# A change to a kernel

A Trainium2 kernel in raw Bass for eight cores. Each change is traced through the code before it is run; then its result is given, and at the end why.

## The inputs

From the reference program:

~~~python
kernel_name = 'mk_hybrid_d1_jaxref_r8_d0d799'
~~~

The reference program's inputs, by name, type and shape, before any split over the cores:

~~~text
L0_attn_a_x: float32 [4, 512, 256]
L0_attn_a_Wq_sem: float32 [128, 256]
L0_attn_a_Wk_sem: float32 [128, 256]
L0_attn_a_Wq_geo: float32 [128, 256]
L0_attn_a_Wk_geo: float32 [128, 256]
L0_attn_a_Wv: float32 [256, 256]
L0_attn_a_Wo: float32 [256, 256]
L0_attn_b_Wqg: float32 [256, 3072]
L0_attn_b_Wkv: float32 [256, 3072]
L0_attn_b_Wo: float32 [2048, 256]
L0_attn_b_ls_iaw: float32 [16]
L0_attn_b_ls_hws: float32 [16]
L0_ffn_w1: float32 [704, 256]
L0_ffn_w2: float32 [704, 256]
L0_ffn_w3: float32 [256, 704]
~~~

## The kernel

This version passes the check below. Parts that the changes do not touch are left out, as marked.

~~~python
from contextlib import ExitStack
import concourse.bass as bass
from concourse import mybir
F32 = mybir.dt.float32
F32R = mybir.dt.float32r
BF16 = mybir.dt.bfloat16
ALU = mybir.AluOpType
ACT = mybir.ActivationFunctionType
AX = mybir.AxisListType
P = 128
B, S, DM = 4, 512, 256
H = 16
NCORES = 8
HALVES = NCORES // B
OWN = S // HALVES
TB, TO = S // P, OWN // P
KD = DM // P
DH = 16
NG, GH = 4, 4
HALF = DH // 2
MROWS = 2
PIECE = 2
KROWS = 3 * DH
PIECES = H // PIECE
MASKED = -1e30
DK, DV = 64, 128
NPAIR = H // 2
PW = 2 * (DK + 2 * DV)
KC, VC, GC = 0, 2 * DK, 2 * DK + 2 * DV
QW = 2 * 2 * DK
FF = 704
NF = -(-FF // P)
FP = NF * P
LN_EPS, Q_EPS, NORM_EPS = 1e-5, 1e-8, 1e-12
def program(nc, x, consts, own, wqk, wv, wo_a, w12, w3, wb, wq, ls, out):
    ctx = ExitStack()
    with ctx:
        def sb(name, shape, dt=F32):
            return ctx.enter_context(nc.sbuf_tensor(name, shape, dt))
        def sem(name):
            return ctx.enter_context(nc.semaphore(name))
# ... lines 42 to 52 left out
        ident = sb("ident", [P, P])[:, :]
# ... lines 54 to 58 left out
        zero = sb("zero", [P, 1])
# ... lines 60 to 72 left out
        total = sb("total", [P, 3])
        thr = sb("thr", [P, 3, 3])
        mx = sb("mx", [P, PIECE * TB])
        m2 = sb("m2", [P, MROWS * PIECE * TB], F32R)
        mT = sb("mT", [MROWS * PIECE * TB, P])
        rden = sb("rden", [P, TB, GH])
        region = ExitStack()
        def sa(name, shape, dt=F32):
            return region.enter_context(nc.sbuf_tensor(name, shape, dt))
# ... lines 82 to 86 left out
        U = sa("U", [P, 2 * GH * 1280])
        PT = U[:, :].rearrange("p (b g c) -> p b g c", b=2, g=GH)
        wqk_raw, wv_raw, woa_raw = U[:, 0:1536], U[:, 1536:2048], U[:, 2048:2560]
        trig = U[:, 2560:3584].rearrange("p (i t) -> p i t", i=2)
        rot = U[:, 3584:5632].rearrange("p (u y t) -> p u y t", u=2, y=2)
        parts = U[:, 5632:9728].rearrange("p (g a t) -> p g a t", g=NG, a=2)
        vg = sa("vg", [P, TB, H, 2 * DH])
        OTs = sa("OTs", [P, 2, S])
        att = sa("att", [P, TB, DM])
        qs = sa("qs", [P, NG, GH, S], F32R)
        ks = sa("ks", [P, NG, GH, S], F32R)
        region.close()
        w_raw = [sb(f"w_raw{i}", [P, KD * PW + 2 * DM]) for i in range(2)]
        qw_raw = sb("qw_raw", [P, KD * QW])
# ... lines 101 to 126 left out
        bias = [sb(f"bias{i}", [P, TB, 2]) for i in range(2)]
# ... lines 128 to 138 left out
        psum = ctx.enter_context(nc.psum_tensor("psum", [P, 8 * 512], F32))
        bank = [psum[:, i * 512:(i + 1) * 512] for i in range(8)]
        x_in = [sem(f"x_in{h}") for h in range(2)]
        (ident_in, mask_in, ones_in, trig_in, wv_in, woa_in, ls_in, y_out) = (sem(n) for n in (
            "ident_in", "mask_in", "ones_in", "trig_in", "wv_in", "woa_in", "ls_in", "y_out"))
        wqk_in = [sem(f"wqk_in{k}") for k in range(KD)]
        ffn_in = [sem(f"ffn_in{w}") for w in range(3)]
        (half_set, warm_set, mask_zero, bf_const, qs_zero, trig_one, ks_warm, wq_zero, wa_hi, wa_lo) = (sem(n) for n in (
            "half_set", "warm_set", "mask_zero", "bf_const", "qs_zero", "trig_one", "ks_warm", "wq_zero", "wa_hi", "wa_lo"))
        wq_hi = [sem(f"wq_hi{k}") for k in range(KD)]
        wq_lo = [sem(f"wq_lo{k}") for k in range(KD)]
        (as_done, as_tot, tot_out, thr_set, below_set, wq_set) = (sem(n) for n in (
            "as_done", "as_tot", "tot_out", "thr_set", "below_set", "wq_set"))
        (ln_stats, ln_mv, ln_eps, ln_rstd, ln_xn, ln_tp, ln_hi, ln_lo) = (sem(n) for n in (
            "ln_stats", "ln_mv", "ln_eps", "ln_rstd", "ln_xn", "ln_tp", "ln_hi", "ln_lo"))
        (pj_mm, pj_t, pj_rot, pj_hi, pj_lo, v_mm, v_out, vg_pad, ks_ones) = (sem(n) for n in (
            "pj_mm", "pj_t", "pj_rot", "pj_hi", "pj_lo", "v_mm", "v_out", "vg_pad", "ks_ones"))
        stack_in = [sem(f"stack_in{g}") for g in range(NG)]
        (p1_mm, p1_red, m_split, m_tr, m_copied) = (sem(n) for n in (
            "p1_mm", "p1_red", "m_split", "m_tr", "m_copied"))
        m_in = [sem(f"m_in{q}") for q in range(PIECES)]
        wb_in = [sem(f"wb_in{i}") for i in range(2)]
        (p2_mm, p2_exp, pv_mm, ot_copied, ot_tr, den_inv, att_set, at_tr, at_hi, at_lo, oa_mm, x_a) = (sem(n) for n in (
            "p2_mm", "p2_exp", "pv_mm", "ot_copied", "ot_tr", "den_inv", "att_set", "at_tr", "at_hi", "at_lo", "oa_mm", "x_a"))
# ... lines 163 to 183 left out
        P2_AT = [0, 512, 1024, 896]
        OT_BANK, TR_BANK = 3, 7
        V_BANKS, OUT_BANKS = [2, 3], [4, 5]
        PJ_BANKS = ((2, 3), (4, 5), (6, 7), (0, 1))
        STEPS = NG * GH
        LAG = 4
        STACKED = 6 * 16
        PLAIN, SWAPPED = 0, 1
        def of_groups(w, k, kind, y):
            tiles = w[:, k * 1024:(k + 1) * 1024].rearrange("p (g i s y c) -> p g i s y c", g=NG, i=2, s=2, y=2)
            return tiles[:, :, kind, :, y, :]
        def wqk_of(k, m):
            return wqk_raw[:, k * 768:(k + 1) * 768].rearrange("p (s m g c) -> p m g s c", s=2, m=3, g=NG)[:, m]
        WQK = ((PLAIN, 0, 0), (PLAIN, 1, 1), (SWAPPED, 1, 2))
        DOWN_BANKS = [4, 7]
        V_AT, XB, YB, ZB = 0, 2, 3, 4
        SIM_BANKS = [5, 6]
        def out_bank(n):
            return ZB if n < H - 1 else XB
        AGG_BANKS = [7, 5]
        KSS_BANK, KSS_AT = 5, OWN
        NSS_BANK, NSS_AT = 7, OWN
        LN_TILES = (TB, TB, TB, TO)
        LN_BEFORE = (0, TB, 2 * TB, 3 * TB, 3 * TB + TO)
        OWN_BANK = 7
        LN_BANKS = ((0, 1), (5, 6), (5, 6), (5, 6))
        FFN_TOK = (S, OWN)
        def ln_rows(u):
            return xres if u < 3 else res
# ... lines 213 to 216 left out
            return range(n * h, n * (h + 1)), slice(n * P * h, n * P * (h + 1)), LN_BEFORE[u] + n * (h + 1)
        def wcols(w, k, c, n):
            return w[:, k * PW + c:k * PW + c + n]
        def stack_row(eng, g, s, slot, a):
            eng.dma_start((qs, ks)[s][slot * DH:(slot + 1) * DH, g, :, :].rearrange("p h t -> p (h t)").bitcast(F32),
                          parts[64 * s:64 * (s + 1), g, a]).then_inc(stack_in[g], 16)
        @block.sync
        def _(sp):
            for h in range(2):
                tiles = ln_half(0, h)[0]
                sp.dma_start(xres[:, tiles.start:tiles.stop, :],
                             x.rearrange("(t p) c -> p t c", p=P)[:, tiles.start:tiles.stop, :]).then_inc(x_in[h], 16)
            sp.dma_start(ident, consts[:, 0:P]).then_inc(ident_in, 16)
            for k in range(KD):
                sp.dma_start(wqk_raw[:, k * 768:(k + 1) * 768], wqk[k * P:(k + 1) * P, :]).then_inc(wqk_in[k], 16)
            sp.wait_ge(trig_one, 1)
            for r in (32, 96):
                sp.dma_start(trig[r:r + 32], consts[r:r + 32, 3 * P:3 * P + 2 * S].rearrange("p (i c) -> p i c", i=2)).then_inc(trig_in, 16)
            sp.dma_start(ones, consts[:, 2 * P:3 * P]).then_inc(ones_in, 16)
            sp.dma_start(wv_raw.rearrange("p (k c) -> p k c", k=KD),
                         wv.rearrange("(k p) c -> p k c", p=P)).then_inc(wv_in, 16)
            sp.wait_ge(mask_zero, 1)
            sp.dma_start(maskrow[:, S - P:S], consts[:, P:2 * P]).then_inc(mask_in, 16)
            sp.dma_start(woa_raw.rearrange("p (k c) -> p k c", k=KD),
                         wo_a.rearrange("(k p) c -> p k c", p=P)).then_inc(woa_in, 16)
            sp.wait_ge(ks_warm, 1)
            sp.wait_ge(ks_ones, 1)
            sp.wait_ge(qs_zero, 2)
            sp.dma_start(w12_raw[:, 0], w12[0].rearrange("(k p) f -> p k f", p=P)).then_inc(ffn_in[0], 16)
            sp.dma_start(w12_raw[:, 1], w12[1].rearrange("(k p) f -> p k f", p=P)).then_inc(ffn_in[1], 16)
            for g in range(NG):
                sp.wait_ge(pj_hi, g + 1)
                for s, slot in ((0, 0), (1, 1), (0, 2), (1, 0)):
                    stack_row(sp, g, s, slot, 0)
                sp.wait_ge(pj_lo, g + 1)
                for s, slot in ((0, 1), (1, 2)):
                    stack_row(sp, g, s, slot, 1)
            sp.dma_start(w3_raw, w3.rearrange("(f p) c -> p f c", p=P)).then_inc(ffn_in[2], 16)
            sp.dma_start(ls_sb[:, :, :], ls).then_inc(ls_in, 16)
            sp.dma_start(own_sb[:, :], own).then_inc(ls_in, 16)
            sp.dma_start(headsum[:, :], consts[:, 3 * P + 2 * S:3 * P + 2 * S + 2]).then_inc(ls_in, 16)
            sp.wait_ge(wq_set, 2)
            for p in range(NPAIR):
                if p == 1:
                    sp.wait_ge(wq_set, 3)
                if p >= 2:
                    sp.wait_ge(w_hi_set, 2 * (p - 1))
                    sp.wait_ge(w_lo_set, 4 * (p - 1))
                sp.dma_start(w_raw[p % 2][:, :], wb[p]).then_inc(wb_in[p % 2], 16)
                if p % 2 == 0:
                    if p:
                        sp.wait_ge(qw_hi_set, p // 2)
                        sp.wait_ge(qw_lo_set, p // 2)
                    else:
                        sp.wait_ge(wq_set, 3)
                    sp.dma_start(qw_raw[:, :], wq[p // 2]).then_inc(qw_in, 16)
            for t in range(TO):
                sp.wait_ge(x_f, 2 + t + 1)
                sp.dma_start(out[t * P:(t + 1) * P, :], res[:, t, :]).then_inc(y_out, 16)
            sp.wait_ge(y_out, TO * 16)
        @block.gpsimd
        def _(pool):
# ... lines 279 to 283 left out
            for k in range(KD):
                pool.memset(of_groups(big_hi, k, SWAPPED, 0).bitcast(F32), 0.0).then_inc(wq_zero, 1)
                pool.memset(of_groups(big_lo, k, SWAPPED, 0).bitcast(F32), 0.0).then_inc(wq_zero, 1)
            pool.memset(ks[:, 2:NG, :, :].bitcast(F32), 1.0).then_inc(ks_ones, 1)
            pool.wait_ge(half_set, 3)
            def ln_rstd_of(u):
                for h in range(2):
                    tiles, _, done = ln_half(u, h)
                    at = slice(tiles.start, tiles.stop)
                    pool.wait_ge(ln_mv, done)
                    pool.tensor_tensor(varied[:, at], mv[:, at, 1], eps[:, at], ALU.add).then_inc(ln_eps, 1)
                    pool.wait_ge(ln_eps, 2 * u + h + 1)
                    pool.tensor_tensor(rstd[:, at], varied[:, at], expo[:, at], ALU.pow).then_inc(ln_rstd, 1)
            ln_rstd_of(0)
            for i, (kind, y, m) in enumerate(WQK):
                pool.wait_ge(wq_hi[0], i + 1)
                pool.tensor_tensor(of_groups(big_lo, 0, kind, y), wqk_of(0, m), of_groups(big_hi, 0, kind, y).bitcast(F32),
                                   ALU.subtract).then_inc(wq_lo[0], 1)
# ... lines 302 to 314 left out
            pool.tensor_scalar(thr[:, 1, :], thr[:, 0, :], 0.5, None, ALU.mult).then_inc(thr_set, 1)
            pool.tensor_scalar(thr[:, 2, :], thr[:, 0, :], -0.5, None, ALU.mult).then_inc(thr_set, 1)
            pool.wait_ge(ls_in, 3 * 16)
            pool.wait_ge(ident_in, 16)
            for i in range(HALVES):
                pool.tensor_scalar(own_ident[:, i, :], ident, own_sb[:, i:i + 1], None, ALU.mult).then_inc(ident_set, 1)
            ln_rstd_of(1)
# ... lines 322 to 395 left out
        @block.scalar
        def _(act):
            act.preload_act_table(ACT.Exp)
            act.wait_ge(warm_set, 2)
            for i in range(2):
                act.activation(qs[:, 2 * i:2 * i + 2].rearrange("p k h t -> p (k h t)"), zero[:, :].broadcast_to([P, 2 * GH * S]),
                               ACT.Copy).then_inc(qs_zero, 1)
            act.wait_ge(wqk_in[0], 16)
            for kind, y, m in WQK:
                act.activation(of_groups(big_hi, 0, kind, y), wqk_of(0, m), ACT.Copy).then_inc(wq_hi[0], 1)
# ... lines 406 to 421 left out
            def sum_weights(w):
                act.wait_ge(ffn_in[w], 16)
                act.activation(quantized[w], raw[w], ACT.Abs, accum_out=asum[:, w:w + 1]).then_inc(as_done, 1)
            act.wait_ge(woa_in, 16)
            act.activation(woa_hi[:, :, :].rearrange("p k c -> p (k c)"), woa_raw, ACT.Copy).then_inc(wa_hi, 1)
            for g in range(NG):
                act.wait_ge(pj_rot, g + 1)
                act.activation(parts[:, g, 0].bitcast(F32R), rot[:, g % 2, 1], ACT.Copy).then_inc(pj_hi, 1)
                if g in (1, 2):
                    sum_weights(g - 1)
            def values_copied(i):
                act.wait_ge(v_mm, i + 1)
                act.activation(vg[:, 2 * i:2 * i + 2, :, 0:DH], bank[V_BANKS[i]].rearrange("p (t h d) -> p t h d", t=2, d=DH),
                               ACT.Copy).then_inc(v_out, 1)
            act.wait_ge(vg_pad, 2)
            values_copied(0)
            def max_out(q):
                k, g = divmod(PIECE * q, GH)
                act.wait_ge(m_tr, q + 1)
                if q >= 1:
                    act.wait_ge(m_in[q - 1], 16)
                act.activation(mT[:, :], bank[TR_BANK][0:MROWS * PIECE * TB, 0:P], ACT.Copy).then_inc(m_copied, 1)
                act.wait_ge(m_copied, q + 1)
                act.wait_ge(p1_red, 3 * PIECE * (q + 1))
                act.dma_start(qs[KROWS:KROWS + MROWS, k, g:g + PIECE, :].rearrange("p h t -> p (h t)").bitcast(F32),
                              mT[:, :]).then_inc(m_in[q], 16)
            def exps(u):
                k, g = divmod(u, GH)
                for j in range(3):
                    act.wait_ge(p2_mm, 3 * u + j + 1)
                    if g == 0 and j == 0:
                        if k >= 2:
                            act.wait_ge(pv_mm, k - 1)
                        elif k == 1:
                            for q in range(NG):
                                act.wait_ge(stack_in[q], STACKED)
                        else:
                            act.wait_ge(wa_lo, 2)
                            act.wait_ge(wq_lo[0], 3)
                            act.wait_ge(wq_lo[1], 3)
                            act.wait_ge(pj_lo, 4)
                    n = (512, 512, 256)[j]
                    act.activation(PT[:, k % 2, g, 512 * j:512 * j + n], bank[P2_BANKS[j][0]][:, 0:n], ACT.Exp,
                                   scale=float(DH) ** -0.5).then_inc(p2_exp, 1)
# ... lines 466 to 470 left out
            def attended_high(c):
                act.wait_ge(at_tr, c + 1)
                act.activation(xT_hi[:, c, :], bank[TR_BANK], ACT.Copy).then_inc(at_hi, 1)
            max_out(0)
            values_copied(1)
            for u in range(STEPS):
                exps(u)
                if u == 8:
                    sum_weights(2)
                if u == 12:
                    act.wait_ge(as_tot, 1)
                    act.activation(total[:, :], bank[4][:, 0:3], ACT.Copy).then_inc(tot_out, 1)
# ... lines 483 to 609 left out
        def _(dve):
# ... lines 611 to 633 left out
                                      hi[:, :, tokens].bitcast(F32), ALU.subtract).then_inc(ln_lo, 1)
            dve.memset(xT_lo[:, 0, :].bitcast(F32), 0.0).then_inc(warm_set, 1)
            dve.memset(zero[:, :], 0.0).then_inc(warm_set, 1)
            dve.memset(ks[:, 0:2, :, :].bitcast(F32), 1.0).then_inc(ks_warm, 1)
            for h in range(2):
                dve.wait_ge(x_in[h], 16)
                ln_stat(0, h)
# ... lines 641 to 644 left out
                dve.tensor_tensor(of_groups(big_lo, 1, kind, y), wqk_of(1, m), of_groups(big_hi, 1, kind, y).bitcast(F32),
                                  ALU.subtract).then_inc(wq_lo[1], 1)
            dve.wait_ge(trig_in, 2 * 16)
            for g in range(NG):
                plain, swapped = (bank[i] for i in PJ_BANKS[g])
                dve.wait_ge(pj_mm, 2 * g + 1)
                dve.tensor_tensor(rot[:, g % 2, 0], plain, trig[:, 0], ALU.mult).then_inc(pj_t, 1)
                dve.wait_ge(pj_mm, 2 * g + 2)
                dve.tensor_tensor(rot[:, g % 2, 1], swapped, trig[:, 1], ALU.mult).then_inc(pj_t, 1)
                dve.wait_ge(pj_t, 2 * g + 2)
                dve.tensor_tensor(rot[:, g % 2, 1], rot[:, g % 2, 1], rot[:, g % 2, 0], ALU.add).then_inc(pj_rot, 1)
                dve.wait_ge(pj_hi, g + 1)
                dve.tensor_tensor(parts[:, g, 1].bitcast(F32R), rot[:, g % 2, 1], parts[:, g, 0], ALU.subtract).then_inc(pj_lo, 1)
            def ternary(w):
                if w == 0:
                    dve.wait_ge(thr_set, 3)
# ... lines 661 to 676 left out
                        c += w
                    last.then_inc(p1_red, 1)
            def split_max(q):
                n = PIECE * TB
                dve.wait_ge(p1_red, 3 * PIECE * (q + 1))
                if q >= 1:
                    dve.wait_ge(m_tr, q)
                dve.tensor_tensor(m2[:, 0:n], zero[:, :].broadcast_to([P, n]), mx[:, :], ALU.subtract).then_inc(m_split, 1)
                dve.wait_ge(m_split, 2 * q + 1)
                dve.scalar_tensor_tensor(m2[:, n:2 * n], mx[:, :], -1.0, m2[:, 0:n].bitcast(F32), ALU.mult, ALU.subtract).then_inc(m_split, 1)
            def normalise(k):
                ot = bank[TR_BANK].rearrange("p (t g c) -> p t g c", t=TB, g=GH)
                dve.wait_ge(ot_tr, k + 1)
                if k >= 1:
                    dve.wait_ge(att_set, k)
                dve.reciprocal(rden[:, :, :], ot[:, :, :, DH:DH + 1].rearrange("p t g o -> p t (g o)")).then_inc(den_inv, 1)
                dve.wait_ge(den_inv, k + 1)
                dve.tensor_tensor(att[:, :, k * GH * DH:(k + 1) * GH * DH].rearrange("p t (g d) -> p t g d", g=GH), ot[:, :, :, 0:DH],
                                  rden[:, :, :].rearrange("p t (g o) -> p t g o", o=1).broadcast_to([P, TB, GH, DH]),
                                  ALU.mult).then_inc(att_set, 1)
            def attended_low(c):
                dve.wait_ge(at_hi, c + 1)
                dve.tensor_tensor(xT_lo[:, c, :], bank[TR_BANK], xT_hi[:, c, :].bitcast(F32), ALU.subtract).then_inc(at_lo, 1)
            dve.wait_ge(mask_in, 16)
            for n in range(STEPS):
                row_max(n)
                if n % PIECE == PIECE - 1:
                    split_max(n // PIECE)
                if n == 11:
                    normalise(0)
            normalise(1)
            ternary(0)
# ... lines 709 to 924 left out
        def _(pe):
# ... lines 926 to 936 left out
            def split_product(to, left, right):
                for i, (a, b) in enumerate(((0, 0), (0, 1), (1, 0))):
                    for k in range(KD):
                        last = pe.matmul(to, left(k)[a], right(k)[b], start=(i == 0 and k == 0), stop=(i == 2 and k == KD - 1))
                return last
# ... lines 942 to 946 left out
                    pe.matmul(bank[to], woa_hi[:, 0, 0:P], woa_hi[:, :, :].rearrange("p k c -> p (k c)"), start=True, stop=True)
            def warm_ones(n):
                for _ in range(n):
                    pe.matmul(bank[TR_BANK], ks[:, 0, 0, 0:P], ks[:, 0, 0, :], start=True, stop=True)
            pe.wait_ge(ks_warm, 1)
            pe.wait_ge(ident_in, 16)
            for h in range(2):
                ln_transpose_half(0, h)
                warm_ones(2 + 6 * h)
            def project_parts(g):
                def tile(kind, products):
                    to = bank[PJ_BANKS[g][kind]]
                    for i in products:
                        w, xt = ((big_hi, xT_hi), (big_hi, xT_lo), (big_lo, xT_hi))[i]
                        for k in range(KD):
                            c = k * 1024 + g * 256 + kind * P
                            last = pe.matmul(to, w[:, c:c + P], xt[:, k, :], start=(i == 0 and k == 0), stop=(i == 2 and k == KD - 1))
                    return last
                if g == 0:
                    pe.wait_ge(wq_zero, 2 * KD)
                    pe.wait_ge(ln_hi, 2)
                    for k in range(KD):
                        pe.wait_ge(wq_hi[k], 3)
                    tile(PLAIN, (0,))
                    tile(SWAPPED, (0,))
                    pe.wait_ge(ln_lo, 2)
                    tile(PLAIN, (1,))
                    tile(SWAPPED, (1,))
                    for k in range(KD):
                        pe.wait_ge(wq_lo[k], 3)
                    tile(PLAIN, (2,)).then_inc(pj_mm, 1)
                    tile(SWAPPED, (2,)).then_inc(pj_mm, 1)
                else:
                    tile(PLAIN, (0, 1, 2)).then_inc(pj_mm, 1)
                    tile(SWAPPED, (0, 1, 2)).then_inc(pj_mm, 1)
            for g in range(NG):
                project_parts(g)
            def project_tokens(i):
                if i == 0:
                    pe.wait_ge(pj_t, 2)
                    pe.wait_ge(wa_lo, 1)
                for t in (2 * i, 2 * i + 1):
                    last = split_product(bank[V_BANKS[i]][:, (t % 2) * DM:(t % 2 + 1) * DM],
                                         lambda k: (xT_hi[:, k, t * P:(t + 1) * P], xT_lo[:, k, t * P:(t + 1) * P]),
                                         lambda k: (wv_hi[:, k, :], wv_lo[:, k, :]))
                last.then_inc(v_mm, 1)
            project_tokens(0)
            def scores1(n):
                k, g = divmod(n, GH)
                if g == 0:
                    pe.wait_ge(stack_in[k], STACKED)
                if n == 0:
                    pe.wait_ge(pj_t, 6)
                for j, (to, its) in enumerate(P1_BANKS):
                    if n:
                        pe.wait_ge(p1_red, 3 * n + j - 2)
                    to, c = bank[to], 0
                    for it in its:
                        last = pe.matmul(to[:, c:c + (it + 1) * P], qs[:, k, g, it * P:(it + 1) * P],
                                         ks[:, k, g, 0:(it + 1) * P], start=True, stop=True)
                        c += (it + 1) * P
                    last.then_inc(p1_mm, 1)
            def scores2(u):
                k, g = divmod(u, GH)
                if u % PIECE == 0:
                    pe.wait_ge(m_in[u // PIECE], 16)
                    if u == 0:
                        pe.wait_ge(bf_const, 2)
                        pe.wait_ge(v_out, 1)
                        pe.wait_ge(pj_t, 2 * NG)
                for j, (to, jts) in enumerate(P2_BANKS):
                    if u:
                        pe.wait_ge(p2_exp, 3 * u + j - 2)
                    to, c = bank[to], 0
                    for jt in jts:
                        w = S - jt * P
                        pe.matmul(to[:, c:c + w], ks[:, k, g, jt * P:(jt + 1) * P], qs[:, k, g, jt * P:S],
                                  start=(c == 0), stop=False, skip_group_check=True)
                        c += w
                    n = len(jts)
                    diagonals = to[:, 0:P] if n == 1 else to.rearrange("p (b c) -> p b c", c=P)[:, 0:4:3, :]
                    pe.matmul(diagonals, mask_b[:, :], ident_b[:, :] if n == 1 else ident_b[:, :].rearrange(
                        "p (o c) -> p o c", o=1).broadcast_to([P, 2, P]), start=False, stop=True,
                              skip_group_check=True).then_inc(p2_mm, 1)
# ... lines 1031 to 1044 left out
            def transpose_max(q):
                pe.wait_ge(m_split, 2 * q + 2)
                if q == 0:
                    pe.wait_ge(pj_t, 6)
                else:
                    pe.wait_ge(m_copied, q)
                if q >= 5:
                    pe.wait_ge(att_set, 1 if q < 7 else 2)
                pe.transpose(bank[TR_BANK][0:MROWS * PIECE * TB, 0:P], m2[:, :].bitcast(F32), ident).then_inc(m_tr, 1)
            def transpose_values(k):
                pe.wait_ge(ot_copied, k + 1)
                pe.wait_ge(m_copied, (5, 7, 8, 8)[k])
                if k >= 1:
                    pe.wait_ge(att_set, k)
                if k >= 2:
                    pe.wait_ge(at_lo, k // 2)
                for t in range(TB):
                    last = pe.transpose(bank[TR_BANK][:, t * P:(t + 1) * P], OTs[:, k % 2, t * P:(t + 1) * P], ident)
                last.then_inc(ot_tr, 1)
            def transpose_attended(c):
                pe.wait_ge(att_set, 2 * c + 2)
                for t in range(TB):
                    last = pe.transpose(bank[TR_BANK][:, t * P:(t + 1) * P], att[:, t, c * P:(c + 1) * P], ident)
                last.then_inc(at_tr, 1)
            for n in range(STEPS + LAG + 2):
                if n in (12, 16, 20):
                    transpose_values(n // GH - 3)
                if n < STEPS:
                    scores1(n)
                if n == 3:
                    project_tokens(1)
                if n == STEPS:
                    pe.wait_ge(as_done, 3)
                    pe.wait_ge(p1_red, 3 * STEPS)
                    pe.matmul(bank[4][:, 0:3], ones, asum[:, :], start=True, stop=True).then_inc(as_tot, 1)
                if 0 <= n - LAG < STEPS:
                    scores2(n - LAG)
                if n >= 2 and n % 2 == 0 and n // 2 <= PIECES:
                    transpose_max(n // 2 - 1)
                if n >= 8 and n % GH == 0:
                    values(n // GH - 2, 0)
# ... lines 1086 to 1337 left out
def kernel(**inputs):
# ... lines 1339 to 1343 left out
    args = {k: nc.dram_tensor("in_" + k, v.shape, mybir.dt.from_np(v.dtype), kind="ExternalInput").ap() for k, v in cores[0].items()}
    out = nc.dram_tensor("out_x", (OWN, DM), F32, kind="ExternalOutput").ap()
# ... lines 1346 to 1349 left out
~~~

## The check

Each version is built for the chip and then run in the instruction-level simulator with its race detector on. The run must end, and the outputs must be finite and agree with the reference within bounds. A version can fail by a data race, a semaphore race, a deadlock, NaN or inf, wrong values, a read of memory that it has not written, or a refusal by the build. The simulator fills memory that was never written with NaN and refuses most reads of bytes that still belong to an earlier tile.

## Change 1, to the kernel above

~~~diff
--- before.py
+++ after.py
@@ -20,7 +20,7 @@
 HALF = DH // 2
 MROWS = 2
 PIECE = 2
-KROWS = 3 * DH
+KROWS = 6 * DH
 PIECES = H // PIECE
 MASKED = -1e30
 DK, DV = 64, 128
@@ -73,8 +73,8 @@
         total = sb("total", [P, 3])
         thr = sb("thr", [P, 3, 3])
         mx = sb("mx", [P, PIECE * TB])
-        m2 = sb("m2", [P, MROWS * PIECE * TB], F32R)
-        mT = sb("mT", [MROWS * PIECE * TB, P])
+        ident_r = sb("ident_r", [P, P], F32R)
+        kones = sb("kones", [P, PIECE])
         rden = sb("rden", [P, TB, GH])
         region = ExitStack()
         def sa(name, shape, dt=F32):
@@ -89,12 +89,15 @@
         wqk_raw, wv_raw, woa_raw = U[:, 0:1536], U[:, 1536:2048], U[:, 2048:2560]
         trig = U[:, 2560:3584].rearrange("p (i t) -> p i t", i=2)
         rot = U[:, 3584:5632].rearrange("p (u y t) -> p u y t", u=2, y=2)
-        parts = U[:, 5632:9728].rearrange("p (g a t) -> p g a t", g=NG, a=2)
         vg = sa("vg", [P, TB, H, 2 * DH])
         OTs = sa("OTs", [P, 2, S])
         att = sa("att", [P, TB, DM])
-        qs = sa("qs", [P, NG, GH, S], F32R)
-        ks = sa("ks", [P, NG, GH, S], F32R)
+        qs = sa("qs", [P, PIECES, S], F32R)
+        ks = sa("ks", [P, H, S], F32R)
+        sel = sa("sel", [P, 2, 6, P], F32R)
+        sel_q, sel_k = sel[:, :, 0:2, :], sel[:, :, 2:6, :]
+        m2 = sa("m2", [P, TB, P], F32R)
+        parts = sa("parts", [P, 3, 2, S], F32R)
         region.close()
         w_raw = [sb(f"w_raw{i}", [P, KD * PW + 2 * DM]) for i in range(2)]
         qw_raw = sb("qw_raw", [P, KD * QW])
@@ -143,20 +146,20 @@
             "ident_in", "mask_in", "ones_in", "trig_in", "wv_in", "woa_in", "ls_in", "y_out"))
         wqk_in = [sem(f"wqk_in{k}") for k in range(KD)]
         ffn_in = [sem(f"ffn_in{w}") for w in range(3)]
-        (half_set, warm_set, mask_zero, bf_const, qs_zero, trig_one, ks_warm, wq_zero, wa_hi, wa_lo) = (sem(n) for n in (
-            "half_set", "warm_set", "mask_zero", "bf_const", "qs_zero", "trig_one", "ks_warm", "wq_zero", "wa_hi", "wa_lo"))
+        (half_set, warm_set, mask_zero, bf_const, m2_zero, trig_one, warm_one, wq_zero, wa_hi, wa_lo) = (sem(n) for n in (
+            "half_set", "warm_set", "mask_zero", "bf_const", "m2_zero", "trig_one", "warm_one", "wq_zero", "wa_hi", "wa_lo"))
+        (sel_zero, sel_set, sel_mm, sel_act, sel_dve) = (sem(n) for n in (
+            "sel_zero", "sel_set", "sel_mm", "sel_act", "sel_dve"))
         wq_hi = [sem(f"wq_hi{k}") for k in range(KD)]
         wq_lo = [sem(f"wq_lo{k}") for k in range(KD)]
         (as_done, as_tot, tot_out, thr_set, below_set, wq_set) = (sem(n) for n in (
             "as_done", "as_tot", "tot_out", "thr_set", "below_set", "wq_set"))
         (ln_stats, ln_mv, ln_eps, ln_rstd, ln_xn, ln_tp, ln_hi, ln_lo) = (sem(n) for n in (
             "ln_stats", "ln_mv", "ln_eps", "ln_rstd", "ln_xn", "ln_tp", "ln_hi", "ln_lo"))
-        (pj_mm, pj_t, pj_rot, pj_hi, pj_lo, v_mm, v_out, vg_pad, ks_ones) = (sem(n) for n in (
-            "pj_mm", "pj_t", "pj_rot", "pj_hi", "pj_lo", "v_mm", "v_out", "vg_pad", "ks_ones"))
-        stack_in = [sem(f"stack_in{g}") for g in range(NG)]
+        (pj_mm, pj_t, pj_rot, pj_hi, pj_lo, v_mm, v_out, vg_pad) = (sem(n) for n in (
+            "pj_mm", "pj_t", "pj_rot", "pj_hi", "pj_lo", "v_mm", "v_out", "vg_pad"))
         (p1_mm, p1_red, m_split, m_tr, m_copied) = (sem(n) for n in (
             "p1_mm", "p1_red", "m_split", "m_tr", "m_copied"))
-        m_in = [sem(f"m_in{q}") for q in range(PIECES)]
         wb_in = [sem(f"wb_in{i}") for i in range(2)]
         (p2_mm, p2_exp, pv_mm, ot_copied, ot_tr, den_inv, att_set, at_tr, at_hi, at_lo, oa_mm, x_a) = (sem(n) for n in (
             "p2_mm", "p2_exp", "pv_mm", "ot_copied", "ot_tr", "den_inv", "att_set", "at_tr", "at_hi", "at_lo", "oa_mm", "x_a"))
@@ -184,10 +187,12 @@
         P2_AT = [0, 512, 1024, 896]
         OT_BANK, TR_BANK = 3, 7
         V_BANKS, OUT_BANKS = [2, 3], [4, 5]
-        PJ_BANKS = ((2, 3), (4, 5), (6, 7), (0, 1))
+        PJ_BANKS = ((2, 3), (4, 5), (6, 7), (2, 3))
+        TILES = 6
+        SEL_BANKS = ((0, 1, 2, 3, 0, 1), (0, 1, 7, 0, 1, 7), (0, 1, 7, 0, 1, 7), (0, 1, 3, 0, 1, 3))
+        SEL_ON_DVE = 5
         STEPS = NG * GH
         LAG = 4
-        STACKED = 6 * 16
         PLAIN, SWAPPED = 0, 1
         def of_groups(w, k, kind, y):
             tiles = w[:, k * 1024:(k + 1) * 1024].rearrange("p (g i s y c) -> p g i s y c", g=NG, i=2, s=2, y=2)
@@ -217,9 +222,11 @@
             return range(n * h, n * (h + 1)), slice(n * P * h, n * P * (h + 1)), LN_BEFORE[u] + n * (h + 1)
         def wcols(w, k, c, n):
             return w[:, k * PW + c:k * PW + c + n]
-        def stack_row(eng, g, s, slot, a):
-            eng.dma_start((qs, ks)[s][slot * DH:(slot + 1) * DH, g, :, :].rearrange("p h t -> p (h t)").bitcast(F32),
-                          parts[64 * s:64 * (s + 1), g, a]).then_inc(stack_in[g], 16)
+        def stacked(n, eng):
+            g, i = divmod(n, TILES)
+            eng.wait_ge(sel_act, g * (TILES - 1) + min(i, SEL_ON_DVE))
+            if g:
+                eng.wait_ge(sel_dve, g)
         @block.sync
         def _(sp):
             for h in range(2):
@@ -239,18 +246,8 @@
             sp.dma_start(maskrow[:, S - P:S], consts[:, P:2 * P]).then_inc(mask_in, 16)
             sp.dma_start(woa_raw.rearrange("p (k c) -> p k c", k=KD),
                          wo_a.rearrange("(k p) c -> p k c", p=P)).then_inc(woa_in, 16)
-            sp.wait_ge(ks_warm, 1)
-            sp.wait_ge(ks_ones, 1)
-            sp.wait_ge(qs_zero, 2)
             sp.dma_start(w12_raw[:, 0], w12[0].rearrange("(k p) f -> p k f", p=P)).then_inc(ffn_in[0], 16)
             sp.dma_start(w12_raw[:, 1], w12[1].rearrange("(k p) f -> p k f", p=P)).then_inc(ffn_in[1], 16)
-            for g in range(NG):
-                sp.wait_ge(pj_hi, g + 1)
-                for s, slot in ((0, 0), (1, 1), (0, 2), (1, 0)):
-                    stack_row(sp, g, s, slot, 0)
-                sp.wait_ge(pj_lo, g + 1)
-                for s, slot in ((0, 1), (1, 2)):
-                    stack_row(sp, g, s, slot, 1)
             sp.dma_start(w3_raw, w3.rearrange("(f p) c -> p f c", p=P)).then_inc(ffn_in[2], 16)
             sp.dma_start(ls_sb[:, :, :], ls).then_inc(ls_in, 16)
             sp.dma_start(own_sb[:, :], own).then_inc(ls_in, 16)
@@ -284,7 +281,7 @@
             for k in range(KD):
                 pool.memset(of_groups(big_hi, k, SWAPPED, 0).bitcast(F32), 0.0).then_inc(wq_zero, 1)
                 pool.memset(of_groups(big_lo, k, SWAPPED, 0).bitcast(F32), 0.0).then_inc(wq_zero, 1)
-            pool.memset(ks[:, 2:NG, :, :].bitcast(F32), 1.0).then_inc(ks_ones, 1)
+            pool.memset(sel[:, :, :, :].bitcast(F32), 0.0).then_inc(sel_zero, 1)
             pool.wait_ge(half_set, 3)
             def ln_rstd_of(u):
                 for h in range(2):
@@ -295,6 +292,21 @@
                     pool.wait_ge(ln_eps, 2 * u + h + 1)
                     pool.tensor_tensor(rstd[:, at], varied[:, at], expo[:, at], ALU.pow).then_inc(ln_rstd, 1)
             ln_rstd_of(0)
+            rows = ident.rearrange("p (s i c h) -> p s c h i", s=2, c=2, h=2)
+            def slot(left, at):
+                return left[:, :, at * 2 * DH:(at + 1) * 2 * DH]
+            pool.wait_ge(ident_in, 16)
+            pool.wait_ge(sel_zero, 1)
+            for part, at in ((0, 0), (0, 1), (1, 2)):
+                pool.tensor_scalar(slot(sel_q[:, part], at).rearrange("p c (h i) -> p c h i", h=2), rows[:, 0],
+                                   1.0, None, ALU.mult).then_inc(sel_set, 1)
+            for part, at in ((0, 0), (1, 1), (0, 2)):
+                for hh in range(2):
+                    pool.tensor_scalar(slot(sel_k[:, part].rearrange("p (c h) m -> p h c m", h=2)[:, hh], at)[:, :, hh * DH:(hh + 1) * DH],
+                                       rows[:, 1, :, hh, :], 1.0, None, ALU.mult).then_inc(sel_set, 1)
+            pool.tensor_scalar(ident_r[:, :], ident, 1.0, None, ALU.mult).then_inc(sel_set, 1)
+            pool.tensor_tensor(kones[:, :], ident[:, KROWS:KROWS + PIECE], ident[:, KROWS + PIECE:KROWS + 2 * PIECE],
+                               ALU.add).then_inc(sel_set, 1)
             for i, (kind, y, m) in enumerate(WQK):
                 pool.wait_ge(wq_hi[0], i + 1)
                 pool.tensor_tensor(of_groups(big_lo, 0, kind, y), wqk_of(0, m), of_groups(big_hi, 0, kind, y).bitcast(F32),
@@ -315,7 +327,6 @@
             pool.tensor_scalar(thr[:, 1, :], thr[:, 0, :], 0.5, None, ALU.mult).then_inc(thr_set, 1)
             pool.tensor_scalar(thr[:, 2, :], thr[:, 0, :], -0.5, None, ALU.mult).then_inc(thr_set, 1)
             pool.wait_ge(ls_in, 3 * 16)
-            pool.wait_ge(ident_in, 16)
             for i in range(HALVES):
                 pool.tensor_scalar(own_ident[:, i, :], ident, own_sb[:, i:i + 1], None, ALU.mult).then_inc(ident_set, 1)
             ln_rstd_of(1)
@@ -396,10 +407,6 @@
         @block.scalar
         def _(act):
             act.preload_act_table(ACT.Exp)
-            act.wait_ge(warm_set, 2)
-            for i in range(2):
-                act.activation(qs[:, 2 * i:2 * i + 2].rearrange("p k h t -> p (k h t)"), zero[:, :].broadcast_to([P, 2 * GH * S]),
-                               ACT.Copy).then_inc(qs_zero, 1)
             act.wait_ge(wqk_in[0], 16)
             for kind, y, m in WQK:
                 act.activation(of_groups(big_hi, 0, kind, y), wqk_of(0, m), ACT.Copy).then_inc(wq_hi[0], 1)
@@ -424,27 +431,40 @@
                 act.activation(quantized[w], raw[w], ACT.Abs, accum_out=asum[:, w:w + 1]).then_inc(as_done, 1)
             act.wait_ge(woa_in, 16)
             act.activation(woa_hi[:, :, :].rearrange("p k c -> p (k c)"), woa_raw, ACT.Copy).then_inc(wa_hi, 1)
-            for g in range(NG):
+            def parts_high(g):
                 act.wait_ge(pj_rot, g + 1)
-                act.activation(parts[:, g, 0].bitcast(F32R), rot[:, g % 2, 1], ACT.Copy).then_inc(pj_hi, 1)
-                if g in (1, 2):
-                    sum_weights(g - 1)
+                if g == 3:
+                    act.wait_ge(sel_mm, TILES)
+                act.activation(parts[:, g % 3, 0], rot[:, g % 2, 1], ACT.Copy).then_inc(pj_hi, 1)
+            def stack(g, first, n):
+                for i in range(first, first + n):
+                    act.wait_ge(sel_mm, TILES * g + i + 1)
+                    pair, r = divmod(i, 3)
+                    src = bank[SEL_BANKS[g][i]]
+                    if r:
+                        act.activation(ks[:, GH * g + 2 * pair + r - 1, :], src, ACT.Identity, bias=kones[:, r - 1:r]).then_inc(sel_act, 1)
+                    else:
+                        act.activation(qs[:, 2 * g + pair, :], src, ACT.Copy).then_inc(sel_act, 1)
             def values_copied(i):
                 act.wait_ge(v_mm, i + 1)
                 act.activation(vg[:, 2 * i:2 * i + 2, :, 0:DH], bank[V_BANKS[i]].rearrange("p (t h d) -> p t h d", t=2, d=DH),
                                ACT.Copy).then_inc(v_out, 1)
+            def max_out(q):
+                act.wait_ge(m_tr, q + 1)
+                act.wait_ge(p1_red, 3 * PIECE * (q + 1))
+                act.activation(qs[KROWS:KROWS + 2 * MROWS, q, :], bank[TR_BANK][KROWS:KROWS + 2 * MROWS, :], ACT.Copy).then_inc(m_copied, 1)
+            parts_high(0)
+            act.wait_ge(sel_set, 11)
+            parts_high(1)
+            parts_high(2)
+            stack(0, 0, 5)
+            parts_high(3)
+            stack(1, 0, 5)
+            stack(2, 0, 5)
             act.wait_ge(vg_pad, 2)
+            max_out(0)
             values_copied(0)
-            def max_out(q):
-                k, g = divmod(PIECE * q, GH)
-                act.wait_ge(m_tr, q + 1)
-                if q >= 1:
-                    act.wait_ge(m_in[q - 1], 16)
-                act.activation(mT[:, :], bank[TR_BANK][0:MROWS * PIECE * TB, 0:P], ACT.Copy).then_inc(m_copied, 1)
-                act.wait_ge(m_copied, q + 1)
-                act.wait_ge(p1_red, 3 * PIECE * (q + 1))
-                act.dma_start(qs[KROWS:KROWS + MROWS, k, g:g + PIECE, :].rearrange("p h t -> p (h t)").bitcast(F32),
-                              mT[:, :]).then_inc(m_in[q], 16)
+            stack(3, 0, 5)
             def exps(u):
                 k, g = divmod(u, GH)
                 for j in range(3):
@@ -453,13 +473,12 @@
                         if k >= 2:
                             act.wait_ge(pv_mm, k - 1)
                         elif k == 1:
-                            for q in range(NG):
-                                act.wait_ge(stack_in[q], STACKED)
+                            act.wait_ge(sel_mm, NG * TILES)
                         else:
                             act.wait_ge(wa_lo, 2)
                             act.wait_ge(wq_lo[0], 3)
                             act.wait_ge(wq_lo[1], 3)
-                            act.wait_ge(pj_lo, 4)
+                            act.wait_ge(pj_lo, NG)
                     n = (512, 512, 256)[j]
                     act.activation(PT[:, k % 2, g, 512 * j:512 * j + n], bank[P2_BANKS[j][0]][:, 0:n], ACT.Exp,
                                    scale=float(DH) ** -0.5).then_inc(p2_exp, 1)
@@ -471,12 +490,12 @@
             def attended_high(c):
                 act.wait_ge(at_tr, c + 1)
                 act.activation(xT_hi[:, c, :], bank[TR_BANK], ACT.Copy).then_inc(at_hi, 1)
-            max_out(0)
-            values_copied(1)
             for u in range(STEPS):
                 exps(u)
-                if u == 8:
-                    sum_weights(2)
+                if u == 0:
+                    values_copied(1)
+                if u in (3, 5, 8):
+                    sum_weights((3, 5, 8).index(u))
                 if u == 12:
                     act.wait_ge(as_tot, 1)
                     act.activation(total[:, :], bank[4][:, 0:3], ACT.Copy).then_inc(tot_out, 1)
@@ -634,7 +653,8 @@
                                       hi[:, :, tokens].bitcast(F32), ALU.subtract).then_inc(ln_lo, 1)
             dve.memset(xT_lo[:, 0, :].bitcast(F32), 0.0).then_inc(warm_set, 1)
             dve.memset(zero[:, :], 0.0).then_inc(warm_set, 1)
-            dve.memset(ks[:, 0:2, :, :].bitcast(F32), 1.0).then_inc(ks_warm, 1)
+            dve.memset(qs[:, 0, :].bitcast(F32), 1.0).then_inc(warm_one, 1)
+            dve.memset(m2[:, :, :].bitcast(F32), 0.0).then_inc(m2_zero, 1)
             for h in range(2):
                 dve.wait_ge(x_in[h], 16)
                 ln_stat(0, h)
@@ -645,16 +665,24 @@
                 dve.tensor_tensor(of_groups(big_lo, 1, kind, y), wqk_of(1, m), of_groups(big_hi, 1, kind, y).bitcast(F32),
                                   ALU.subtract).then_inc(wq_lo[1], 1)
             dve.wait_ge(trig_in, 2 * 16)
-            for g in range(NG):
+            def rotate_low(g):
+                dve.wait_ge(pj_hi, g + 1)
+                dve.tensor_tensor(parts[:, g % 3, 1], rot[:, g % 2, 1], parts[:, g % 3, 0].bitcast(F32), ALU.subtract).then_inc(pj_lo, 1)
+            def rotate(g):
                 plain, swapped = (bank[i] for i in PJ_BANKS[g])
                 dve.wait_ge(pj_mm, 2 * g + 1)
                 dve.tensor_tensor(rot[:, g % 2, 0], plain, trig[:, 0], ALU.mult).then_inc(pj_t, 1)
+                if g:
+                    rotate_low(g - 1)
                 dve.wait_ge(pj_mm, 2 * g + 2)
                 dve.tensor_tensor(rot[:, g % 2, 1], swapped, trig[:, 1], ALU.mult).then_inc(pj_t, 1)
                 dve.wait_ge(pj_t, 2 * g + 2)
                 dve.tensor_tensor(rot[:, g % 2, 1], rot[:, g % 2, 1], rot[:, g % 2, 0], ALU.add).then_inc(pj_rot, 1)
-                dve.wait_ge(pj_hi, g + 1)
-                dve.tensor_tensor(parts[:, g, 1].bitcast(F32R), rot[:, g % 2, 1], parts[:, g, 0], ALU.subtract).then_inc(pj_lo, 1)
+            def stack_last(g):
+                if g == 0:
+                    dve.wait_ge(sel_set, 11)
+                dve.wait_ge(sel_mm, TILES * (g + 1))
+                dve.tensor_scalar(ks[:, GH * (g + 1) - 1, :], bank[SEL_BANKS[g][SEL_ON_DVE]], kones[:, 1:2], None, ALU.add).then_inc(sel_dve, 1)
             def ternary(w):
                 if w == 0:
                     dve.wait_ge(thr_set, 3)
@@ -677,13 +705,17 @@
                         c += w
                     last.then_inc(p1_red, 1)
             def split_max(q):
-                n = PIECE * TB
+                rows = m2[:, :, KROWS:KROWS + 2 * MROWS].rearrange("p t (r h) -> p r h t", r=MROWS)
+                found = mx[:, :].rearrange("p (h t) -> p h t", h=PIECE)
                 dve.wait_ge(p1_red, 3 * PIECE * (q + 1))
                 if q >= 1:
                     dve.wait_ge(m_tr, q)
-                dve.tensor_tensor(m2[:, 0:n], zero[:, :].broadcast_to([P, n]), mx[:, :], ALU.subtract).then_inc(m_split, 1)
+                else:
+                    dve.wait_ge(m2_zero, 1)
+                dve.tensor_tensor(rows[:, 0], zero[:, :].rearrange("p (o u) -> p o u", o=1).broadcast_to([P, PIECE, TB]),
+                                  found, ALU.subtract).then_inc(m_split, 1)
                 dve.wait_ge(m_split, 2 * q + 1)
-                dve.scalar_tensor_tensor(m2[:, n:2 * n], mx[:, :], -1.0, m2[:, 0:n].bitcast(F32), ALU.mult, ALU.subtract).then_inc(m_split, 1)
+                dve.scalar_tensor_tensor(rows[:, 1], found, -1.0, rows[:, 0].bitcast(F32), ALU.mult, ALU.subtract).then_inc(m_split, 1)
             def normalise(k):
                 ot = bank[TR_BANK].rearrange("p (t g c) -> p t g c", t=TB, g=GH)
                 dve.wait_ge(ot_tr, k + 1)
@@ -697,11 +729,20 @@
             def attended_low(c):
                 dve.wait_ge(at_hi, c + 1)
                 dve.tensor_tensor(xT_lo[:, c, :], bank[TR_BANK], xT_hi[:, c, :].bitcast(F32), ALU.subtract).then_inc(at_lo, 1)
+            rotate(0)
+            rotate(1)
+            rotate(2)
+            stack_last(0)
+            rotate(3)
+            rotate_low(3)
+            stack_last(1)
             dve.wait_ge(mask_in, 16)
             for n in range(STEPS):
                 row_max(n)
                 if n % PIECE == PIECE - 1:
                     split_max(n // PIECE)
+                if n in (1, 3):
+                    stack_last((n + 3) // 2)
                 if n == 11:
                     normalise(0)
             normalise(1)
@@ -947,8 +988,8 @@
                     pe.matmul(bank[to], woa_hi[:, 0, 0:P], woa_hi[:, :, :].rearrange("p k c -> p (k c)"), start=True, stop=True)
             def warm_ones(n):
                 for _ in range(n):
-                    pe.matmul(bank[TR_BANK], ks[:, 0, 0, 0:P], ks[:, 0, 0, :], start=True, stop=True)
-            pe.wait_ge(ks_warm, 1)
+                    pe.matmul(bank[TR_BANK], qs[:, 0, 0:P], qs[:, 0, :], start=True, stop=True)
+            pe.wait_ge(warm_one, 1)
             pe.wait_ge(ident_in, 16)
             for h in range(2):
                 ln_transpose_half(0, h)
@@ -962,6 +1003,8 @@
                             c = k * 1024 + g * 256 + kind * P
                             last = pe.matmul(to, w[:, c:c + P], xt[:, k, :], start=(i == 0 and k == 0), stop=(i == 2 and k == KD - 1))
                     return last
+                if g == 3:
+                    stacked(4, pe)
                 if g == 0:
                     pe.wait_ge(wq_zero, 2 * KD)
                     pe.wait_ge(ln_hi, 2)
@@ -979,22 +1022,48 @@
                 else:
                     tile(PLAIN, (0, 1, 2)).then_inc(pj_mm, 1)
                     tile(SWAPPED, (0, 1, 2)).then_inc(pj_mm, 1)
-            for g in range(NG):
-                project_parts(g)
             def project_tokens(i):
                 if i == 0:
-                    pe.wait_ge(pj_t, 2)
+                    pe.wait_ge(pj_t, 2 * NG)
                     pe.wait_ge(wa_lo, 1)
+                else:
+                    stacked(NG * TILES, pe)
                 for t in (2 * i, 2 * i + 1):
                     last = split_product(bank[V_BANKS[i]][:, (t % 2) * DM:(t % 2 + 1) * DM],
                                          lambda k: (xT_hi[:, k, t * P:(t + 1) * P], xT_lo[:, k, t * P:(t + 1) * P]),
                                          lambda k: (wv_hi[:, k, :], wv_lo[:, k, :]))
                 last.then_inc(v_mm, 1)
-            project_tokens(0)
+            def select(g):
+                for i, to in enumerate(SEL_BANKS[g]):
+                    pair, r = divmod(i, 3)
+                    if i == 0:
+                        pe.wait_ge(pj_hi, g + 1)
+                        pe.wait_ge(pj_lo, g + 1)
+                    if g == 0:
+                        if i == 0:
+                            pe.wait_ge(sel_set, 11)
+                        if i == 2:
+                            pe.wait_ge(pj_t, 2)
+                        if i >= 4:
+                            pe.wait_ge(sel_act, i - 3)
+                    elif g == 3 and i % 3 == 2:
+                        if i == 2:
+                            pe.wait_ge(pj_t, 2 * NG)
+                        else:
+                            stacked(TILES * g + i - 2, pe)
+                    elif i == 2 and g == 1:
+                        pe.wait_ge(pj_t, 6)
+                    elif i < 2 and g == 1:
+                        stacked(TILES + i - 1, pe)
+                    else:
+                        stacked(TILES * g + i - 2, pe)
+                    left = [sel[:, part, 2 + 2 * pair + r - 1 if r else pair, :] for part in range(2)]
+                    for part in range(2):
+                        last = pe.matmul(bank[to], left[part], parts[:, g % 3, part], start=(part == 0), stop=(part == 1))
+                    last.then_inc(sel_mm, 1)
             def scores1(n):
                 k, g = divmod(n, GH)
-                if g == 0:
-                    pe.wait_ge(stack_in[k], STACKED)
+                stacked(TILES * k + 3 * (g // 2) + g % 2 + 2, pe)
                 if n == 0:
                     pe.wait_ge(pj_t, 6)
                 for j, (to, its) in enumerate(P1_BANKS):
@@ -1002,14 +1071,13 @@
                         pe.wait_ge(p1_red, 3 * n + j - 2)
                     to, c = bank[to], 0
                     for it in its:
-                        last = pe.matmul(to[:, c:c + (it + 1) * P], qs[:, k, g, it * P:(it + 1) * P],
-                                         ks[:, k, g, 0:(it + 1) * P], start=True, stop=True)
+                        last = pe.matmul(to[:, c:c + (it + 1) * P], qs[:, n // PIECE, it * P:(it + 1) * P],
+                                         ks[:, n, 0:(it + 1) * P], start=True, stop=True)
                         c += (it + 1) * P
                     last.then_inc(p1_mm, 1)
             def scores2(u):
-                k, g = divmod(u, GH)
                 if u % PIECE == 0:
-                    pe.wait_ge(m_in[u // PIECE], 16)
+                    pe.wait_ge(m_copied, u // PIECE + 1)
                     if u == 0:
                         pe.wait_ge(bf_const, 2)
                         pe.wait_ge(v_out, 1)
@@ -1020,7 +1088,7 @@
                     to, c = bank[to], 0
                     for jt in jts:
                         w = S - jt * P
-                        pe.matmul(to[:, c:c + w], ks[:, k, g, jt * P:(jt + 1) * P], qs[:, k, g, jt * P:S],
+                        pe.matmul(to[:, c:c + w], ks[:, u, jt * P:(jt + 1) * P], qs[:, u // PIECE, jt * P:S],
                                   start=(c == 0), stop=False, skip_group_check=True)
                         c += w
                     n = len(jts)
@@ -1045,12 +1113,14 @@
             def transpose_max(q):
                 pe.wait_ge(m_split, 2 * q + 2)
                 if q == 0:
-                    pe.wait_ge(pj_t, 6)
+                    stacked(3 * TILES, pe)
                 else:
                     pe.wait_ge(m_copied, q)
                 if q >= 5:
                     pe.wait_ge(att_set, 1 if q < 7 else 2)
-                pe.transpose(bank[TR_BANK][0:MROWS * PIECE * TB, 0:P], m2[:, :].bitcast(F32), ident).then_inc(m_tr, 1)
+                for t in range(TB):
+                    last = pe.matmul(bank[TR_BANK][:, t * P:(t + 1) * P], m2[:, t, :], ident_r[:, :], start=True, stop=True)
+                last.then_inc(m_tr, 1)
             def transpose_values(k):
                 pe.wait_ge(ot_copied, k + 1)
                 pe.wait_ge(m_copied, (5, 7, 8, 8)[k])
@@ -1066,20 +1136,33 @@
                 for t in range(TB):
                     last = pe.transpose(bank[TR_BANK][:, t * P:(t + 1) * P], att[:, t, c * P:(c + 1) * P], ident)
                 last.then_inc(at_tr, 1)
-            for n in range(STEPS + LAG + 2):
+            for g in range(3):
+                project_parts(g)
+            select(0)
+            project_parts(3)
+            select(1)
+            scores1(0)
+            scores1(1)
+            select(2)
+            scores1(2)
+            transpose_max(0)
+            project_tokens(0)
+            scores1(3)
+            select(3)
+            for n in range(4, STEPS + LAG + 2):
                 if n in (12, 16, 20):
                     transpose_values(n // GH - 3)
                 if n < STEPS:
                     scores1(n)
-                if n == 3:
-                    project_tokens(1)
                 if n == STEPS:
                     pe.wait_ge(as_done, 3)
                     pe.wait_ge(p1_red, 3 * STEPS)
                     pe.matmul(bank[4][:, 0:3], ones, asum[:, :], start=True, stop=True).then_inc(as_tot, 1)
                 if 0 <= n - LAG < STEPS:
                     scores2(n - LAG)
-                if n >= 2 and n % 2 == 0 and n // 2 <= PIECES:
+                if n == 5:
+                    project_tokens(1)
+                if n % 2 == 0 and n // 2 <= PIECES:
                     transpose_max(n // 2 - 1)
                 if n >= 8 and n % GH == 0:
                     values(n // GH - 2, 0)
~~~

### Trace

1. The hunks in order:
   - `KROWS` goes from 48 to 96.
   - `mT` goes and `m2` moves into the region. `ident_r` and `kones` are new.
   - `qs` becomes [P,8,512] and `ks` [P,16,512]. `sel` is new, and `parts` becomes [P,3,2,512].
   - Semaphores `qs_zero`, `ks_warm`, `ks_ones`, `stack_in` and `m_in` go. `m2_zero`, `warm_one`, `sel_zero`, `sel_set`, `sel_mm`, `sel_act` and `sel_dve` come.
   - `PJ_BANKS[3]` becomes (2,3). `SEL_BANKS` uses banks 0, 1, 2, 3 and 7. `stacked` replaces `stack_row`.
   - SP loses the stacking DMAs. Pool zeroes and fills `sel`, then writes `ident_r` and `kones`.
   - ACT gets `parts_high`, `stack` and a direct `max_out`, with `values_copied` moved. DVE gets a split `rotate`, `stack_last` and a new `split_max`.
   - PE gets `select`, matmul transposes of the maxima and an unrolled start of the main loop.

2. Selection shapes. `ident` splits as s2·i16·c2·h2 = 128. `sel_q` takes slots 0..2 of 32 columns each, 96 in all. Each head's K slot fills 16 columns and leaves the other head's 16 zero. Increments of `sel_set` are 3 + 6 + 1 + 1 = 11, matching `wait_ge(sel_set, 11)`. The fills follow `pool.wait_ge(sel_zero, 1)`, so the zeroing lands first.

3. Rows of the maxima. `kones` column h is ident[96+h] + ident[98+h], so head 0 has rows 96 and 98. `split_max` writes columns as (r h), that is 96 + 2r + h, which agrees. `max_out` copies partitions 96..99, starting on a quadrant. Before that, rows 96..127 of `qs` are zero from the unset columns of `sel`, so `scores1` adds zero.

4. Are `rot` and `parts` overwritten early? `rotate(2)` rewrites rot[:,0,1] after `rotate_low(0)`, which waited `pj_hi` 1, so ACT had read it. `parts_high(3)` reuses slot 0 after `sel_mm` 6, when `select(0)` has finished. `rotate_low(3)` waits `pj_hi` 4 and inherits that. Both reuses are ordered.

5. `select(0)`, banks 0,1,2,3,0,1. Banks 2 and 3 wait `pj_t` 2. i=4 waits `sel_act` 1 and i=5 waits 2, the copies of tiles 0 and 1. `project_parts(3)` writes banks 2 and 3 after `stacked(4)`, i.e. `sel_act` 4, so tiles 2 and 3 are out.

6. `select(1)`, banks 0,1,7,0,1,7. i=0 waits `stacked(5)`: act 5, tile 4 out of bank 0. i=1 waits `stacked(6)`: dve 1, tile 5 out of bank 1. i=2 waits `pj_t` 6 for bank 7. i=3 waits act 6, i=4 act 7, i=5 act 8. Each is the previous user of its bank.

7. `select(2)`: i=0 waits act 9, i=1 act 10, i=2 `stacked(12)` with dve 2. `transpose_max(0)` waits `stacked(18)`: act 15 and dve 3, so bank 7 is free.

8. Deadlock? DVE runs `stack_last(0)` before `rotate(3)`; it needs `sel_mm` 6, and `select(0)` precedes `project_parts(3)` on PE. `stack_last(1)` needs 12, and `select(1)` precedes `scores1(0)`. After `row_max(1)`, DVE needs 18, which `select(2)` gives before `scores1(2)`. After `row_max(3)` it needs 24: `select(3)` follows `scores1(3)` and needs only ACT copies and dve 3. ACT reaches `stack(3,0,5)` after `m_tr` 1 and `v_mm` 1, both issued before `select(3)`. `values_copied(1)` follows `exps(0)`, and `project_tokens(1)` comes at n=5 after `scores2(1)`, which needs only `exps(0)`. No cycle appears.

9. `select(3)`, banks 0,1,3,0,1,3. i=0 waits act 14, i=1 act 15, i=2 `pj_t` 8, i=3 act 16, i=4 act 17, i=5 `stacked(21)`, act 18. When PE leaves `select(3)`, only tiles 0..2 of group 3 are known copied. Tile 3 (bank 0, act 19) and tile 4 (bank 1, act 20) may still be under ACT's read.

10. Who next writes banks 0 and 1? At n=4, `scores1(4)` waits `stacked(8)`, only act 7 and dve 1, and `p1_red` 10, 11, 12, which come from `row_max(3)`. DVE issues that before `stack_last(3)`, so it carries nothing about tiles 3 and 4. Then `scores2(0)` waits `m_copied` 1, `bf_const` 2, `v_out` 1 and `pj_t` 8. On ACT, `max_out(0)` and `values_copied(0)` stand before `stack(3, 0, 5)`, so neither count implies act 19 or 20. `pj_t` is DVE's. With u = 0 the `p2_exp` wait is skipped.

11. Is `P2_BANKS` on banks 0 and 1? Its line is left out, but the printed waits fix it closely. The old `scores2(0)` waited `pj_t` 2*NG, when group 3 projected into (0,1), and `v_out` 1, for bank 2. `scores1` waits `pj_t` 6, the banks of groups 1 and 2, and bank 4 is guarded by `p1_red`. Banks 3 and 7 are OT and TR. Three P2 banks therefore fall on 0, 1 and 2. Each of the three gets written in u=0 with no wait between, so their order does not matter.

12. Thus PE writes bank 0 while nothing orders it after ACT's `activation(qs[:, 7, :], bank[0])`, and likewise bank 1 against `ks[:, 14, :]`. The Trainium skill's PSUM page says an engine pair on one bank and quadrant collides and must be semaphore-guarded by bank. `project_tokens(1)` does wait `stacked(24)` (act 20, dve 4), but it is issued at n=5, after `scores2(0)` and `scores2(1)`.

13. Could ACT be done in time anyway? PE passes one selection tile and ten score matmuls first, so the values may come out right. That is elapsed time, and no semaphore records it.

14. Remaining places. The region grows: qs 16 KiB + ks 32 + sel 6 + m2 2 + parts 12 = 68 KiB, against 64 for the old `qs` and `ks`, while 16 KiB of `parts` inside `U` stays allocated. What overlays that tail lies partly in left-out lines. `warm_ones` reads `qs[:, 0]` after `warm_one`, and ACT overwrites it only after `sel_mm` 1 from the same PE queue. Bank 3 for `project_tokens(1)` is covered by `stacked(24)`.

15. Weighing: the selection logic, counts and queue order hold, and no value fault or cycle was found. The fault that stands is the unordered reuse of banks 0 and 1 by `scores2(0)` after `select(3)`. It is missing from the semaphore order on every schedule, so the race detector should report it first. The reservation is that the bank list is inferred from waits.

Verdict before the run: it fails with a data race (chance of passing: 17 in 100).

### Result

The version failed with a data race.

~~~text
PsumBankConflict: PSUM bank conflict (core 0): PE WRITE(psum) and the earlier Activation READ(psum) both use PSUM bank 0, partitions 0-31, and nothing orders them: the earlier instruction is Activation instruction #37 and engine PE is only synchronized with Activation instructions through #36.
Prior Instruction I-454 : ACT Activation wait:S[sel_mm]>=22 out=[dt.float32r@qs_set+3584:[[4096, 128], [1, 512]]] in=[dt.float32@psum_set:[[4096, 128], [1, 512]], 0, 1, 0] func=ActivationFunctionType.Copy  update:S[sel_act]++1
Current Instruction I-2456 :  PE Matmult wait:S[pj_t]>=8 out=[dt.float32@psum_set:[[4096, 128], [1, 512]]] in=[dt.float32r@qs_set:[[4096, 128], [1, 512]], dt.float32r@ks_set:[[8192, 128], [1, 128]]] start_tensor_calc=True stop_tensor_calc=False tile_size=(128, 128) tile_position=(0, 0) 
~~~

## Trying a fix

Steps 9, 10 and 12 found it: ACT #37, waiting `sel_mm` 22, copies bank 0 into `qs[:, 7]`; PE's matmul in `scores2(0)`, waiting `pj_t` 8, knows only #36, `sel_act` 18. `stacked(NG * TILES, pe)` there supplies 20, covering bank 1, and `sel_dve` 4.

~~~diff
--- before.py
+++ after.py
@@ -1080,4 +1080,5 @@
                     pe.wait_ge(m_copied, u // PIECE + 1)
                     if u == 0:
+                        stacked(NG * TILES, pe)
                         pe.wait_ge(bf_const, 2)
                         pe.wait_ge(v_out, 1)
~~~

PE now waits for every selection copy before its first `scores2` write. No cycle arises: `stack(3, 0, 5)` precedes `exps(0)`, and `stack_last(3)` needs `row_max(3)`, `split_max(1)` and `sel_mm` 24, all fed by work PE issues earlier. No memory or increment is added. The remaining risk is a later fault in left-out lines, such as reuse of the larger region, that this stop hid. Chance of passing: 88 in 100.

The patched version passed the check.

The pass confirms that the reported race is gone and that the added wait makes no cycle; the patched version was not run on a chip. It cures the fault. `sel_dve` 4 orders a little more than banks 0 and 1 need: `stacked(NG * TILES - 1, pe)` would give `sel_act` 20 with `sel_dve` 3. "covering bank 1" rests on `P2_BANKS`, a left-out line: likely, not shown.

## Why change 1 failed

The rule comes from the Trainium skill's PSUM page: accesses of two engines to one PSUM bank and quadrant must be kept apart by a semaphore. In the passing kernel group 3 projected into banks (0, 1) and DVE read them, so `pe.wait_ge(pj_t, 2 * NG)` covered the last reader. The change lets ACT read tiles 3 and 4 of `select(3)` last from these banks and leaves that wait as it was. On a chip an overlap raises an error and mostly spoils the read; how often it would occur was not measured.

The trace in hindsight. Steps 9, 10 and 12 decided it. Step 8 is false in saying that `select(3)` "needs only ACT copies and dve 3": it also waits for `pj_hi` 4, `pj_lo` 4 and `pj_t` 8, all raised before DVE's `row_max(0)`, so its finding of no cycle stands. Step 13's "ten score matmuls" is likely false: `scores1(4)` issues one matmul per row tile, and four row tiles cover ten 128-column blocks; `P1_BANKS` is left out. Its "one selection tile" fits bank 1; after the bank 0 tile, tiles 4 and 5 both follow. Step 11 inferred `P2_BANKS` from waits. The message confirms bank 0; banks 1 and 2 stay likely. Step 14 left open what overlays the grown region; the patched version's pass shows no fault there that the check can see.

To carry over. When a change gives PSUM banks a new last reader on another engine, check that the next writer waits, directly or through other waits, for that reader's completed reads of the last tiles, and not only for the reader that the old wait named.
